# A change to a kernel

A Trainium2 kernel in raw Bass. Each change is traced through the code before it is run; then its result is given, and at the end why.

## The inputs

The reference program's inputs, by name, type and shape:

~~~text
r_dense_features: float32 [512, 128]
ids: int32 [512, 26]
tbl_0: float32 [125000, 128]
tbl_1: float32 [1250, 128]
tbl_2: float32 [1250, 128]
tbl_3: float32 [12500, 128]
tbl_4: float32 [1250, 128]
tbl_5: float32 [12500, 128]
tbl_6: float32 [12500, 128]
tbl_7: float32 [1000, 128]
tbl_8: float32 [1250, 128]
tbl_9: float32 [1250, 128]
tbl_10: float32 [12500, 128]
tbl_11: float32 [1250, 128]
tbl_12: float32 [12500, 128]
tbl_13: float32 [12500, 128]
tbl_14: float32 [1000, 128]
tbl_15: float32 [12500, 128]
tbl_16: float32 [1250, 128]
tbl_17: float32 [1000, 128]
tbl_18: float32 [1250, 128]
tbl_19: float32 [1000, 128]
tbl_20: float32 [1000, 128]
tbl_21: float32 [12500, 128]
tbl_22: float32 [1000, 128]
tbl_23: float32 [1000, 128]
tbl_24: float32 [1000, 128]
tbl_25: float32 [1000, 128]
W_top1: float32 [607, 512]
b_top1: float32 [512]
W_top2: float32 [512, 256]
b_top2: float32 [256]
W_top3: float32 [256, 1]
~~~

## The kernel

This version passes the check below.

~~~python
import concourse.bass as bass
from concourse import mybir
from contextlib import ExitStack
BATCH = 512
D = 128
P = 128
ROWS = [125000, 1250, 1250, 12500, 1250, 12500, 12500, 1000, 1250, 1250, 12500, 1250, 12500,
        12500, 1000, 12500, 1250, 1000, 1250, 1000, 1000, 12500, 1000, 1000, 1000, 1000]
NUM_SPARSE = len(ROWS)
F = NUM_SPARSE + 1
H1, H2 = 512, 256
NT = BATCH // P
ONE_HOT = [7, 14, 17, 19, 20, 22, 23, 24]
GATHERED = [i for i in range(NUM_SPARSE) if i not in ONE_HOT]
ORDER = [0] + [i + 1 for i in ONE_HOT + GATHERED]
G0 = 1 + len(ONE_HOT)
KR = 125
C = ROWS[ONE_HOT[0]] // KR
GROUPS = [GATHERED[i:i + 4] for i in range(0, len(GATHERED), 4)]
NG = len(GATHERED)
AFTER_QUARTER = [[[0, 1], [2], [3, 4], []], [[0], [1], [2], []]]
Q = 32
SLOTS = 6
FOLDED = F - 1 - P // Q * SLOTS
G1 = 1 + FOLDED
NQ = 4
QS = P // NQ
PAIR = 2 * P
PARTS = SLOTS + 1
TABLE_RING = 3
SPLIT_RING = 3
OH_RING = 6
EARLY = list(range(len(ONE_HOT) % TABLE_RING * C * D // H1, (len(ONE_HOT) % TABLE_RING + 1) * C * D // H1))
LATE = [c for c in range(SLOTS) if c not in EARLY]
W1_ORDER = [SLOTS] + EARLY + LATE
ACT_CHUNKS = [[C - 1] if k % 2 == 0 else [3, C - 1] for k in range(len(ONE_HOT))]
def made_by_act(k, c):
    return sum(map(len, ACT_CHUNKS[:k])) + len([i for i in ACT_CHUNKS[k] if i < c])
def made_by_dve(k, c):
    return C * k + c - made_by_act(k, c)
def pair_rows():
    row = D
    for a in range(F):
        for b in range(a + 1, F):
            f, g = sorted((ORDER.index(a), ORDER.index(b)))
            if g < G1:
                yield F + f, g - 1, row
            else:
                yield Q * ((g - G1) // SLOTS) + f, (g - G1) % SLOTS, row
            row += 1
def dlrm_tower(nc, dense_t, idx_dram, oh_ids, tables, w1_dram, wd_dram, b1_dram, w2_dram, b2_dram, w3_dram, out):
    fp32 = mybir.dt.float32
    f32r = mybir.dt.float32r
    i32 = mybir.dt.int32
    ALU = mybir.AluOpType
    ACT = mybir.ActivationFunctionType
    ctx = ExitStack()
    with ctx:
        def sb(name, shape, dt=fp32):
            return ctx.enter_context(nc.sbuf_tensor(name, shape, dt))
        def sem(name):
            return ctx.enter_context(nc.semaphore(name))
        idx = sb("idx", [P, NT, NUM_SPARSE], i32)
        rows = sb("rows", [P, 2, NG, D])
        space = sb("space", [P, PARTS * H1])
        table = space[:, 0:TABLE_RING * C * D].rearrange("p (r n) -> p r n", r=TABLE_RING)
        w1 = space[:, :].rearrange("p (c n) -> p c n", c=PARTS)
        table_hi = sb("table_hi", [P, SPLIT_RING, C * D], f32r)
        table_lo = sb("table_lo", [P, SPLIT_RING, C * D], f32r)
        ids_all = sb("ids_all", [P, TABLE_RING, BATCH], i32)
        square = sb("square", [P, BATCH])
        one = sb("one", [P, 1])
        one_hot = sb("one_hot", [P, OH_RING, BATCH], f32r)
        row_no_i = sb("row_no_i", [P, C], i32)
        row_no = sb("row_no", [P, C])
        minus_row_no = sb("minus_row_no", [P, C])
        ident = sb("ident", [P, P])
        e_t = sb("e_t", [D, BATCH, Q])
        dense = sb("dense", [D, BATCH])
        dense_hi = sb("dense_hi", [D, BATCH], f32r)
        dense_lo = sb("dense_lo", [D, BATCH], f32r)
        z = sb("z", [P, SLOTS, P])
        z_hi = sb("z_hi", [P, SLOTS, PAIR], f32r)
        z_lo = sb("z_lo", [P, SLOTS, PAIR], f32r)
        w1_hi = sb("w1_hi", [P, PARTS, H1], f32r)
        w1_lo = sb("w1_lo", [P, PARTS, H1], f32r)
        w2 = sb("w2", [P, H1 // P, H2])
        w3 = sb("w3", [P, H2 // P])
        b1 = sb("b1", [P, H1 // P])
        b2 = sb("b2", [P, H2 // P])
        h1 = sb("h1", [P, H1 // P, PAIR])
        h2 = square[:, :].rearrange("p (m b) -> p m b", m=H2 // P)
        y = sb("y", [1, BATCH])
        ps = ctx.enter_context(nc.psum_tensor("ps", [P, 8 * 512], fp32))
        bank = ps[:, :].rearrange("p (k n) -> p k n", k=8)
        gram = ps[:, :].rearrange("p (k t n) -> p k t n", k=4, n=P)
        l1_bank = [4, 5, 0, 1]
        idx_in = sem("idx_in")
        dense_in = sem("dense_in")
        ids_in = [sem(f"ids_in{i}") for i in range(TABLE_RING)]
        table_in = [[sem(f"table_in{i}_{h}") for h in range(2)] for i in range(TABLE_RING)]
        w_in = sem("w_in")
        wd_in = sem("wd_in")
        w1_early = sem("w1_early")
        w1_late = sem("w1_late")
        rows_in = [[sem(f"rows_in{t}_{q}") for q in range(len(GROUPS))] for t in range(NT)]
        cleared = sem("cleared")
        ident_ready = sem("ident_ready")
        iota_ready = sem("iota_ready")
        row_no_ready = sem("row_no_ready")
        pad_ready = sem("pad_ready")
        z_cleared = sem("z_cleared")
        copies_ready = sem("copies_ready")
        folded_act = sem("folded_act")
        folded_dve = sem("folded_dve")
        dense_ready = sem("dense_ready")
        dense_hi_ready = sem("dense_hi_ready")
        dense_lo_ready = sem("dense_lo_ready")
        w1_summed = sem("w1_summed")
        w1_hi_ready = sem("w1_hi_ready")
        w1_lo_ready = sem("w1_lo_ready")
        hi_ready = sem("hi_ready")
        lo_ready = sem("lo_ready")
        squared = sem("squared")
        one_hot_dve = sem("one_hot_dve")
        one_hot_act = sem("one_hot_act")
        one_hot_used = sem("one_hot_used")
        transposed = sem("transposed")
        table_kept = sem("table_kept")
        kept_act = sem("kept_act")
        kept_dve = sem("kept_dve")
        gram_done = sem("gram_done")
        z_act = sem("z_act")
        z_dve = sem("z_dve")
        z_hi_act = sem("z_hi_act")
        z_hi_dve = sem("z_hi_dve")
        z_lo_ready = sem("z_lo_ready")
        h1_done = sem("h1_done")
        h1_act = sem("h1_act")
        h1_dve = sem("h1_dve")
        h2_done = sem("h2_done")
        h2_act = sem("h2_act")
        h2_dve = sem("h2_dve")
        y_done = sem("y_done")
        y_kept = sem("y_kept")
        stored = sem("stored")
        def half_cols(h):
            return slice(h * C // 2 * D, (h + 1) * C // 2 * D)
        def wait_groups(eng, n):
            eng.wait_ge(kept_act, (n + 1) // 2)
            if n >= 2:
                eng.wait_ge(kept_dve, n // 2)
        def group_places(t, q):
            f = G0 + 4 * q
            return e_t[:, t * P:(t + 1) * P, f:f + len(GROUPS[q])].rearrange("p b f -> p f b")
        def group_bank(t, q):
            k = q if t == 0 else 6 + (t * len(GROUPS) + q) % 2
            return bank[:, k, 0:P * len(GROUPS[q])].rearrange("p (f b) -> p f b", b=P)
        def take_interactions(copy, eng, folded, t, q, quadrants):
            i = NQ * t + q
            two_banks = gram[:, i % (2 * NQ) % 3, :, :]
            def take(s, j, rows, g0, n):
                b0 = QS * q + s
                return copy(z[Q * j:Q * j + rows, 0:n, b0:b0 + QS - 3:4].rearrange("p c t -> p t c"),
                            two_banks[Q * s:Q * s + rows, :, F * s + g0:F * s + g0 + n])
            for s in quadrants:
                take(s, 0, Q, 1, FOLDED).then_inc(folded, 1)
            for s in quadrants:
                for j in range(1, 4):
                    take(s, j, Q, G1 + SLOTS * j, SLOTS)
            if i == 0:
                eng.wait_ge(z_cleared, 1)
            eng.wait_ge(folded, len(quadrants) * (i + 1))
            for s in quadrants:
                last = take(s, 0, F, G1, SLOTS)
            return last
        def z_quarter(array, t, q, s0, s1):
            b0 = QS * q + (0 if array is z else t % 2 * P)
            return array[:, :, b0:b0 + QS].rearrange("p c (g s) -> p c g s", s=4)[:, :, :, s0:s1]
        block = ctx.enter_context(nc.Block())
        @block.sync
        def _(sp):
            sp.dma_start(idx[:], idx_dram).then_inc(idx_in, 16)
            for k, f in enumerate(ONE_HOT):
                slot = k % TABLE_RING
                src = tables[f].rearrange("(p c) d -> p (c d)", p=KR)
                if k >= TABLE_RING:
                    sp.wait_ge(one_hot_dve, made_by_dve(k - TABLE_RING + 1, 0))
                    sp.wait_ge(one_hot_act, made_by_act(k - TABLE_RING + 1, 0))
                sp.dma_start(ids_all[:, slot, :], oh_ids[k:k + 1, :].partition_broadcast(P)).then_inc(ids_in[slot], 16)
                if k >= TABLE_RING:
                    sp.wait_ge(hi_ready, 2 * (k - TABLE_RING + 1))
                    sp.wait_ge(lo_ready, 2 * (k - TABLE_RING + 1))
                for h in range(2):
                    cols = half_cols(h)
                    sp.dma_start(table[0:112, slot, cols], src[0:112, cols]).then_inc(table_in[slot][h], 16)
                    sp.dma_start(table[112:KR, slot, cols], src[112:KR, cols]).then_inc(table_in[slot][h], 16)
                if k == 0:
                    sp.dma_start(dense[:], dense_t).then_inc(dense_in, 16)
            sp.dma_start(w2[:], w2_dram).then_inc(w_in, 16)
            sp.dma_start(w3[:], w3_dram).then_inc(w_in, 16)
            sp.dma_start(b1[:], b1_dram).then_inc(w_in, 16)
            sp.dma_start(b2[:], b2_dram).then_inc(w_in, 16)
            sp.dma_start(w1[:, SLOTS, :], wd_dram[0]).then_inc(wd_in, 16)
            sp.dma_start(h1[:, 0:2, :].rearrange("p n b -> p (n b)"), wd_dram[1]).then_inc(wd_in, 16)
            sp.wait_ge(hi_ready, 2 * (len(ONE_HOT) - 2))
            sp.wait_ge(lo_ready, 2 * (len(ONE_HOT) - 2))
            sp.dma_start(w1[:, EARLY[0]:EARLY[-1] + 1, :], w1_dram[:, EARLY[0]:EARLY[-1] + 1, :]).then_inc(w1_early, 16)
            sp.wait_ge(hi_ready, 2 * len(ONE_HOT))
            sp.wait_ge(lo_ready, 2 * len(ONE_HOT))
            sp.dma_start(w1[:, LATE[0]:LATE[-1] + 1, :], w1_dram[:, LATE[0]:LATE[-1] + 1, :]).then_inc(w1_late, 16)
            sp.wait_ge(y_kept, NT // 2)
            sp.dma_start(out, y[:]).then_inc(stored, 16)
            sp.wait_ge(stored, 16)
        @block.gpsimd
        def _(pool):
            nc.gpsimd.iota(row_no_i[:], pattern=[[1, C]], base=0, channel_multiplier=C).then_inc(iota_ready, 1)
            nc.gpsimd.memset(ident[:], 0.0).then_inc(cleared, 1)
            pool.wait_ge(cleared, 1)
            nc.gpsimd.affine_select(out=ident[:], in_=ident[:], compare_op=ALU.not_equal, fill=1.0, base=0,
                                    pattern=[[-1, P]], channel_multiplier=1).then_inc(ident_ready, 1)
            pool.wait_ge(idx_in, 16)
            for t in range(NT):
                for n, f in enumerate(GATHERED):
                    if t >= 2 and n % 4 == 0:
                        pool.wait_ge(transposed, (t - 2) * len(GROUPS) + n // 4 + 1)
                    nc.gpsimd.indirect_dma_start(
                        out=rows[:, t % 2, n, :], out_offset=None, in_=tables[f],
                        in_offset=bass.IndirectOffsetOnAxis(ap=idx[:, t, f:f + 1], axis=0),
                    ).then_inc(rows_in[t][n // 4], 16)
        @block.vector
        def _(dve):
            nc.vector.memset(e_t[:, :, F + FOLDED:Q], 0.0).then_inc(pad_ready, 1)
            nc.vector.memset(z[0:Q, FOLDED:SLOTS, :], 0.0).then_inc(z_cleared, 1)
            dve.wait_ge(iota_ready, 1)
            nc.vector.tensor_copy(row_no[:], row_no_i[:]).then_inc(row_no_ready, 1)
            nc.vector.tensor_scalar(minus_row_no[:], row_no_i[:], -1.0, None, ALU.mult).then_inc(row_no_ready, 1)
            nc.vector.memset(one[:], 1.0).then_inc(row_no_ready, 1)
            dve.wait_ge(row_no_ready, 3)
            def table_rest(k, h):
                cols = half_cols(h)
                dve.wait_ge(hi_ready, 2 * k + h + 1)
                if k >= SPLIT_RING:
                    dve.wait_ge(one_hot_used, C * (k - SPLIT_RING + 1))
                nc.vector.tensor_tensor(table_lo[0:KR, k % SPLIT_RING, cols], table[0:KR, k % TABLE_RING, cols],
                                        table_hi[0:KR, k % SPLIT_RING, cols].bitcast(fp32), ALU.subtract
                                        ).then_inc(lo_ready, 1)
            for k in range(len(ONE_HOT)):
                for c in range(C):
                    if k == 0 and c == 2:
                        table_rest(0, 0)
                    if c == 3:
                        table_rest(k, 1)
                    if c == C - 1 and k + 1 < len(ONE_HOT):
                        table_rest(k + 1, 0)
                    if c in ACT_CHUNKS[k]:
                        continue
                    if c == 0:
                        dve.wait_ge(ids_in[k % TABLE_RING], 16 * (k // TABLE_RING + 1))
                    n = C * k + c
                    if n >= OH_RING:
                        dve.wait_ge(one_hot_used, n - OH_RING + 1)
                    nc.vector.tensor_scalar(one_hot[0:KR, n % OH_RING, :], ids_all[0:KR, k % TABLE_RING, :],
                                            row_no[0:KR, c:c + 1], None, ALU.is_equal).then_inc(one_hot_dve, 1)
            def keep_groups(t, qs):
                for q in qs:
                    n = t * len(GROUPS) + q
                    if n % 2:
                        dve.wait_ge(transposed, n + 1)
                        nc.vector.tensor_copy(group_places(t, q), group_bank(t, q)).then_inc(kept_dve, 1)
            def z_rest(i):
                def quarter(array):
                    return z_quarter(array, i // NQ, i % NQ, 0, 4)
                dve.wait_ge(z_hi_dve, i + 1)
                dve.wait_ge(z_hi_act, i + 1)
                nc.vector.tensor_tensor(quarter(z_lo), quarter(z), quarter(z_hi).bitcast(fp32), ALU.subtract
                                        ).then_inc(z_lo_ready, 1)
            keep_groups(0, range(len(GROUPS)))
            dve.wait_ge(dense_hi_ready, 1)
            nc.vector.tensor_tensor(dense_lo[:], dense[:], dense_hi[:].bitcast(fp32), ALU.subtract
                                    ).then_inc(dense_lo_ready, 1)
            dve.wait_ge(wd_in, 32)
            nc.vector.tensor_tensor(w1[:, SLOTS, :], w1[:, SLOTS, :], h1[:, 0:2, :].rearrange("p n b -> p (n b)"),
                                    ALU.add).then_inc(w1_summed, 1)
            def weights_rest(i):
                c = W1_ORDER[i]
                dve.wait_ge(w1_hi_ready, i + 1)
                nc.vector.tensor_tensor(w1_lo[:, c, :], w1[:, c, :], w1_hi[:, c, :].bitcast(fp32),
                                        ALU.subtract).then_inc(w1_lo_ready, 1)
            for i in range(1 + len(EARLY)):
                weights_rest(i)
            for t in range(NT):
                for q in range(NQ):
                    i = NQ * t + q
                    dve.wait_ge(gram_done, i + 1)
                    if i >= NQ:
                        dve.wait_ge(z_lo_ready, i - NQ + 1)
                    take_interactions(nc.vector.tensor_copy, dve, folded_dve, t, q, (0, 1)).then_inc(z_dve, 1)
                    dve.wait_ge(z_dve, i + 1)
                    nc.vector.tensor_copy(z_quarter(z_hi, t, q, 0, 2), z_quarter(z, t, q, 0, 2)).then_inc(z_hi_dve, 1)
                    if t < NT - 1:
                        keep_groups(t + 1, AFTER_QUARTER[t % 2][q])
                    if q or t % 2:
                        z_rest(i - 1)
                    if q == NQ - 1 and t % 2:
                        z_rest(i)
                    if 1 <= i < PARTS - len(EARLY):
                        weights_rest(i + len(EARLY))
                if t % 2 == 0:
                    continue
                u = t // 2
                if u == 0:
                    dve.wait_ge(w_in, 16 * 4)
                for n in (1, 3):
                    dve.wait_ge(h1_done, 4 * u + n + 1)
                    nc.vector.tensor_scalar(h1[:, n, :], bank[:, l1_bank[n], 0:PAIR], b1[:, n:n + 1], 0.0,
                                            ALU.add, ALU.max).then_inc(h1_dve, 1)
                if t < NT - 1:
                    keep_groups(t + 1, range(3, len(GROUPS)))
                dve.wait_ge(h2_done, 2 * u + 2)
                nc.vector.tensor_scalar(h2[:, 1, :], bank[:, 3, 0:PAIR], b2[:, 1:2], 0.0, ALU.add, ALU.max
                                        ).then_inc(h2_dve, 1)
        @block.scalar
        def _(act):
            def keep_table(k):
                act.wait_ge(one_hot_used, C * (k + 1))
                nc.scalar.copy(e_t[:, :, 1 + k], bank[:, 6 + k % 2, :]).then_inc(table_kept, 1)
            def round_table(k, h):
                cols = half_cols(h)
                act.wait_ge(table_in[k % TABLE_RING][h], 32 * (k // TABLE_RING + 1))
                if k >= SPLIT_RING:
                    act.wait_ge(one_hot_used, C * (k - SPLIT_RING + 1))
                nc.scalar.copy(table_hi[0:KR, k % SPLIT_RING, cols], table[0:KR, k % TABLE_RING, cols]
                               ).then_inc(hi_ready, 1)
            def make_one_hot(k, c, half):
                made = made_by_act(k, c)
                if c == ACT_CHUNKS[k][0]:
                    act.wait_ge(ids_in[k % TABLE_RING], 16 * (k // TABLE_RING + 1))
                if made:
                    act.wait_ge(one_hot_act, made)
                nc.scalar.activation(square[0:KR, :], ids_all[0:KR, k % TABLE_RING, :], ACT.Square,
                                     bias=minus_row_no[0:KR, c:c + 1]).then_inc(squared, 1)
                if k + 1 < len(ONE_HOT):
                    for h in half:
                        round_table(k + 1, h)
                n = C * k + c
                if n >= OH_RING:
                    act.wait_ge(one_hot_used, n - OH_RING + 1)
                act.wait_ge(squared, made + 1)
                nc.scalar.activation(one_hot[0:KR, n % OH_RING, :], square[0:KR, :], ACT.Relu,
                                     bias=one[0:KR, :], scale=-2.0).then_inc(one_hot_act, 1)
            round_table(0, 0)
            round_table(0, 1)
            act.wait_ge(row_no_ready, 3)
            for k in range(len(ONE_HOT)):
                halves = [[0, 1]] if len(ACT_CHUNKS[k]) == 1 else [[0], [1]]
                for c, half in zip(ACT_CHUNKS[k], halves):
                    make_one_hot(k, c, half)
                if k >= 1:
                    keep_table(k - 1)
                if k == 2:
                    act.wait_ge(dense_in, 16)
                    nc.scalar.copy(e_t[:, :, 0], dense[:]).then_inc(dense_ready, 1)
                    nc.scalar.copy(e_t[:, :, F], dense[:]).then_inc(copies_ready, 1)
                if k == 4:
                    nc.scalar.copy(dense_hi[:], dense[:]).then_inc(dense_hi_ready, 1)
                    act.wait_ge(table_kept, 1)
                    nc.scalar.copy(e_t[:, :, F + 1], e_t[:, :, 1]).then_inc(copies_ready, 1)
            def keep_groups(t, qs):
                for q in qs:
                    n = t * len(GROUPS) + q
                    if n % 2 == 0:
                        act.wait_ge(transposed, n + 1)
                        nc.scalar.copy(group_places(t, q), group_bank(t, q)).then_inc(kept_act, 1)
            keep_groups(0, range(len(GROUPS)))
            keep_table(len(ONE_HOT) - 1)
            def round_weights(i):
                if i == 0:
                    act.wait_ge(w1_summed, 1)
                if i == 1:
                    act.wait_ge(w1_early, 16)
                if i == 1 + len(EARLY):
                    act.wait_ge(w1_late, 16)
                c = W1_ORDER[i]
                nc.scalar.copy(w1_hi[:, c, :], w1[:, c, :]).then_inc(w1_hi_ready, 1)
            for i in range(1 + len(EARLY)):
                round_weights(i)
            for t in range(NT):
                for q in range(NQ):
                    i = NQ * t + q
                    act.wait_ge(gram_done, i + 1)
                    if i >= NQ:
                        act.wait_ge(z_lo_ready, i - NQ + 1)
                    take_interactions(nc.scalar.copy, act, folded_act, t, q, (2, 3)).then_inc(z_act, 1)
                    act.wait_ge(z_act, i + 1)
                    nc.scalar.copy(z_quarter(z_hi, t, q, 2, 4), z_quarter(z, t, q, 2, 4)).then_inc(z_hi_act, 1)
                    if t < NT - 1:
                        keep_groups(t + 1, AFTER_QUARTER[t % 2][q])
                    if i + 1 + len(EARLY) < PARTS:
                        round_weights(i + 1 + len(EARLY))
                if t % 2 == 0:
                    continue
                u = t // 2
                if u == 0:
                    act.wait_ge(w_in, 16 * 4)
                for n in (0, 2):
                    act.wait_ge(h1_done, 4 * u + n + 1)
                    nc.scalar.activation(h1[:, n, :], bank[:, l1_bank[n], 0:PAIR], ACT.Relu, bias=b1[:, n:n + 1]
                                         ).then_inc(h1_act, 1)
                if t < NT - 1:
                    keep_groups(t + 1, range(3, len(GROUPS)))
                act.wait_ge(h2_done, 2 * u + 1)
                nc.scalar.activation(h2[:, 0, :], bank[:, 2, 0:PAIR], ACT.Relu, bias=b2[:, 0:1]).then_inc(h2_act, 1)
                act.wait_ge(y_done, u + 1)
                nc.scalar.copy(y[:, u * PAIR:(u + 1) * PAIR], bank[0:1, 2, PAIR:2 * PAIR]).then_inc(y_kept, 1)
        @block.tensor
        def _(pe):
            def transpose_groups(t, qs):
                for q in qs:
                    n = t * len(GROUPS) + q
                    pe.wait_ge(rows_in[t][q], 16 * len(GROUPS[q]))
                    if n >= len(GROUPS) + 2:
                        wait_groups(pe, n - 1)
                    for i in range(len(GROUPS[q])):
                        last = nc.tensor.transpose(group_bank(t, q)[:, i, :], rows[:, t % 2, 4 * q + i, :], ident[:])
                    last.then_inc(transposed, 1)
            pe.wait_ge(ident_ready, 1)
            n = 0
            for k in range(len(ONE_HOT)):
                q = k - len(ONE_HOT) + len(GROUPS)
                if q >= 0:
                    transpose_groups(0, [q])
                if k >= 2:
                    pe.wait_ge(table_kept, k - 1)
                for c in range(C):
                    if c in (0, C // 2):
                        pe.wait_ge(hi_ready, 2 * k + int(c > 0) + 1)
                        pe.wait_ge(lo_ready, 2 * k + int(c > 0) + 1)
                    if c in ACT_CHUNKS[k]:
                        pe.wait_ge(one_hot_act, made_by_act(k, c) + 1)
                    else:
                        pe.wait_ge(one_hot_dve, made_by_dve(k, c) + 1)
                    rows_c = slice(c * D, (c + 1) * D)
                    nc.tensor.matmul(bank[:, 6 + k % 2, :], table_hi[0:KR, k % SPLIT_RING, rows_c],
                                     one_hot[0:KR, n % OH_RING, :], start=c == 0, stop=False)
                    nc.tensor.matmul(bank[:, 6 + k % 2, :], table_lo[0:KR, k % SPLIT_RING, rows_c],
                                     one_hot[0:KR, n % OH_RING, :], start=False, stop=c == C - 1
                                     ).then_inc(one_hot_used, 1)
                    n += 1
            for t in range(NT):
                u = t // 2
                wait_groups(pe, (t + 1) * len(GROUPS))
                if t == 0:
                    pe.wait_ge(pad_ready, 1)
                    pe.wait_ge(dense_ready, 1)
                    pe.wait_ge(copies_ready, FOLDED)
                    pe.wait_ge(table_kept, len(ONE_HOT))
                for q in range(NQ):
                    i = t % 2 * NQ + q
                    if i >= 3:
                        pe.wait_ge(z_act, NQ * t + q - 2)
                        pe.wait_ge(z_dve, NQ * t + q - 2)
                    elif i == 1 and u:
                        pe.wait_ge(y_kept, u)
                    for g in range(QS // 4):
                        b0 = t * P + q * QS + 4 * g
                        last = nc.tensor.matmul(gram[:, i % 3, g, 0:4 * F],
                                                e_t[:, b0:b0 + 4, :].rearrange("p s f -> p (s f)"),
                                                e_t[:, b0:b0 + 4, 0:F], start=True, stop=True)
                    last.then_inc(gram_done, 1)
                    if t < NT - 1:
                        transpose_groups(t + 1, AFTER_QUARTER[t % 2][q])
                if t % 2 == 0:
                    continue
                cols = slice(u * PAIR, (u + 1) * PAIR)
                def layer1(n, weights, part, x, start=False, stop=False):
                    return nc.tensor.matmul(bank[:, l1_bank[n], 0:PAIR], weights[:, part, n * P:(n + 1) * P], x,
                                            start=start, stop=stop)
                if u == 0:
                    pe.wait_ge(dense_lo_ready, 1)
                    pe.wait_ge(w1_hi_ready, 1)
                    pe.wait_ge(w1_lo_ready, 1)
                for n in range(H1 // P):
                    if n % 2 == 0:
                        pe.wait_ge(z_act, NQ * t + 2 + n // 2)
                        pe.wait_ge(z_dve, NQ * t + 2 + n // 2)
                    layer1(n, w1_hi, SLOTS, dense_hi[:, cols], start=True)
                    layer1(n, w1_hi, SLOTS, dense_lo[:, cols])
                    layer1(n, w1_lo, SLOTS, dense_hi[:, cols])
                if u == 0:
                    pe.wait_ge(w1_hi_ready, PARTS)
                    pe.wait_ge(w1_lo_ready, PARTS)
                pe.wait_ge(z_hi_act, NQ * (t + 1))
                pe.wait_ge(z_hi_dve, NQ * (t + 1))
                for n in range(H1 // P):
                    for c in range(SLOTS):
                        layer1(n, w1_hi, c, z_hi[:, c, :])
                        layer1(n, w1_lo, c, z_hi[:, c, :])
                    if n == 0:
                        pe.wait_ge(z_lo_ready, NQ * (t + 1))
                    for c in range(SLOTS):
                        last = layer1(n, w1_hi, c, z_lo[:, c, :], stop=c == SLOTS - 1)
                    last.then_inc(h1_done, 1)
                if t < NT - 1:
                    transpose_groups(t + 1, range(3, len(GROUPS)))
                for m in range(H2 // P):
                    for n in range(H1 // P):
                        if m == 0:
                            if n % 2 == 0:
                                pe.wait_ge(h1_act, 2 * u + n // 2 + 1)
                            else:
                                pe.wait_ge(h1_dve, 2 * u + n // 2 + 1)
                        last = nc.tensor.matmul(bank[:, 2 + m, 0:PAIR], w2[:, n, m * P:(m + 1) * P], h1[:, n, :],
                                                start=n == 0, stop=n == H1 // P - 1)
                    last.then_inc(h2_done, 1)
                y_row = bank[0:1, 2, PAIR:2 * PAIR]
                pe.wait_ge(h2_act, u + 1)
                nc.tensor.matmul(y_row, w3[:, 0:1], h2[:, 0, :], start=True, stop=False)
                pe.wait_ge(h2_dve, u + 1)
                nc.tensor.matmul(y_row, w3[:, 1:2], h2[:, 1, :], start=False, stop=True).then_inc(y_done, 1)
def kernel(**inputs):
    import numpy as np
    import concourse.bacc as bacc
    from concourse.bass_utils import run_bass_kernel_spmd
    ids = np.asarray(inputs["ids"])
    w1 = np.asarray(inputs["W_top1"])
    pairs = D + F * (F - 1) // 2
    w1_laid = np.zeros((P, SLOTS, H1), w1.dtype)
    for p, c, row in pair_rows():
        w1_laid[p, c] = w1[row]
    laid_out = {
        "dense_t": np.asarray(inputs["r_dense_features"]).T,
        "idx": ids.reshape(NT, P, NUM_SPARSE).transpose(1, 0, 2),
        "oh_ids": ids.T[ONE_HOT],
        "w1": w1_laid,
        "wd": np.stack([w1[0:D], w1[pairs:pairs + D]]),
        "b1": np.asarray(inputs["b_top1"]).reshape(H1 // P, P).T,
        "w2": np.asarray(inputs["W_top2"]).reshape(H1 // P, P, H2).transpose(1, 0, 2),
        "b2": np.asarray(inputs["b_top2"]).reshape(H2 // P, P).T,
        "w3": np.asarray(inputs["W_top3"]).reshape(H2 // P, P).T,
    }
    laid_out.update({f"tbl_{i}": inputs[f"tbl_{i}"] for i in range(NUM_SPARSE)})
    nc = bacc.Bacc("TRN2", target_bir_lowering=False, num_devices=1)
    arrays, dram = {}, {}
    for name, a in laid_out.items():
        a = np.ascontiguousarray(a)
        arrays[f"in_{name}"] = a
        dram[name] = nc.dram_tensor(f"in_{name}", a.shape, mybir.dt.from_np(a.dtype), kind="ExternalInput").ap()
    out = nc.dram_tensor("out_y", (1, BATCH), mybir.dt.float32, kind="ExternalOutput").ap()
    dlrm_tower(nc, dram["dense_t"], dram["idx"], dram["oh_ids"], [dram[f"tbl_{i}"] for i in range(NUM_SPARSE)],
               dram["w1"], dram["wd"], dram["b1"], dram["w2"], dram["b2"], dram["w3"], out)
    result = run_bass_kernel_spmd(nc, [arrays], core_ids=[0])
    return result.results[0]["out_y"].reshape(BATCH, 1)
~~~

## The check

Each version is built for the chip and then run in the instruction-level simulator with its race detector on. The run must end, and the outputs must be finite and agree with the reference within bounds. A version can fail by a data race, a semaphore race, a deadlock, NaN or inf, wrong values, a read of memory that it has not written, or a refusal by the build. The simulator fills memory that was never written with NaN and refuses most reads of bytes that still belong to an earlier tile.

## Change 1, to the kernel above

~~~diff
--- before.py
+++ after.py
@@ -89,6 +89,10 @@
         b1 = sb("b1", [P, H1 // P])
         b2 = sb("b2", [P, H2 // P])
         h1 = sb("h1", [P, H1 // P, PAIR])
+        w2_hi = table_hi[:, 0, :].rearrange("p (n m) -> p n m", n=H1 // P)
+        w2_lo = table_lo[:, 0, :].rearrange("p (n m) -> p n m", n=H1 // P)
+        h1_hi = table_hi[:, 1, :].rearrange("p (n b) -> p n b", n=H1 // P)
+        h1_lo = table_lo[:, 1, :].rearrange("p (n b) -> p n b", n=H1 // P)
         h2 = square[:, :].rearrange("p (m b) -> p m b", m=H2 // P)
         y = sb("y", [1, BATCH])
         ps = ctx.enter_context(nc.psum_tensor("ps", [P, 8 * 512], fp32))
@@ -136,8 +140,11 @@
         z_hi_dve = sem("z_hi_dve")
         z_lo_ready = sem("z_lo_ready")
         h1_done = sem("h1_done")
-        h1_act = sem("h1_act")
-        h1_dve = sem("h1_dve")
+        h1_ready = sem("h1_ready")
+        h1_hi_ready = sem("h1_hi_ready")
+        h1_lo_ready = sem("h1_lo_ready")
+        w2_hi_ready = sem("w2_hi_ready")
+        w2_lo_ready = sem("w2_lo_ready")
         h2_done = sem("h2_done")
         h2_act = sem("h2_act")
         h2_dve = sem("h2_dve")
@@ -311,10 +318,17 @@
                 u = t // 2
                 if u == 0:
                     dve.wait_ge(w_in, 16 * 4)
-                for n in (1, 3):
+                    dve.wait_ge(w2_hi_ready, 1)
+                    nc.vector.tensor_tensor(w2_lo[:], w2[:], w2_hi[:].bitcast(fp32), ALU.subtract
+                                            ).then_inc(w2_lo_ready, 1)
+                for n in range(H1 // P):
                     dve.wait_ge(h1_done, 4 * u + n + 1)
+                    dve.wait_ge(h1_hi_ready, 4 * u + n + 1)
                     nc.vector.tensor_scalar(h1[:, n, :], bank[:, l1_bank[n], 0:PAIR], b1[:, n:n + 1], 0.0,
-                                            ALU.add, ALU.max).then_inc(h1_dve, 1)
+                                            ALU.add, ALU.max).then_inc(h1_ready, 1)
+                    dve.wait_ge(h1_ready, 4 * u + n + 1)
+                    nc.vector.tensor_tensor(h1_lo[:, n, :], h1[:, n, :], h1_hi[:, n, :].bitcast(fp32), ALU.subtract
+                                            ).then_inc(h1_lo_ready, 1)
                 if t < NT - 1:
                     keep_groups(t + 1, range(3, len(GROUPS)))
                 dve.wait_ge(h2_done, 2 * u + 2)
@@ -403,10 +417,11 @@
                 u = t // 2
                 if u == 0:
                     act.wait_ge(w_in, 16 * 4)
-                for n in (0, 2):
+                    nc.scalar.copy(w2_hi[:], w2[:]).then_inc(w2_hi_ready, 1)
+                for n in range(H1 // P):
                     act.wait_ge(h1_done, 4 * u + n + 1)
-                    nc.scalar.activation(h1[:, n, :], bank[:, l1_bank[n], 0:PAIR], ACT.Relu, bias=b1[:, n:n + 1]
-                                         ).then_inc(h1_act, 1)
+                    nc.scalar.activation(h1_hi[:, n, :], bank[:, l1_bank[n], 0:PAIR], ACT.Relu, bias=b1[:, n:n + 1]
+                                         ).then_inc(h1_hi_ready, 1)
                 if t < NT - 1:
                     keep_groups(t + 1, range(3, len(GROUPS)))
                 act.wait_ge(h2_done, 2 * u + 1)
@@ -503,16 +518,21 @@
                     last.then_inc(h1_done, 1)
                 if t < NT - 1:
                     transpose_groups(t + 1, range(3, len(GROUPS)))
-                for m in range(H2 // P):
-                    for n in range(H1 // P):
-                        if m == 0:
-                            if n % 2 == 0:
-                                pe.wait_ge(h1_act, 2 * u + n // 2 + 1)
-                            else:
-                                pe.wait_ge(h1_dve, 2 * u + n // 2 + 1)
-                        last = nc.tensor.matmul(bank[:, 2 + m, 0:PAIR], w2[:, n, m * P:(m + 1) * P], h1[:, n, :],
-                                                start=n == 0, stop=n == H1 // P - 1)
-                    last.then_inc(h2_done, 1)
+                if u == 0:
+                    pe.wait_ge(w2_hi_ready, 1)
+                    pe.wait_ge(w2_lo_ready, 1)
+                for n in range(H1 // P):
+                    pe.wait_ge(h1_hi_ready, 4 * u + n + 1)
+                    pe.wait_ge(h1_lo_ready, 4 * u + n + 1)
+                    for m in range(H2 // P):
+                        h2_sum = bank[:, 2 + m, 0:PAIR]
+                        m_cols = slice(m * P, (m + 1) * P)
+                        nc.tensor.matmul(h2_sum, w2_hi[:, n, m_cols], h1_hi[:, n, :], start=n == 0, stop=False)
+                        nc.tensor.matmul(h2_sum, w2_lo[:, n, m_cols], h1_hi[:, n, :], start=False, stop=False)
+                        last = nc.tensor.matmul(h2_sum, w2_hi[:, n, m_cols], h1_lo[:, n, :], start=False,
+                                                stop=n == H1 // P - 1)
+                        if n == H1 // P - 1:
+                            last.then_inc(h2_done, 1)
                 y_row = bank[0:1, 2, PAIR:2 * PAIR]
                 pe.wait_ge(h2_act, u + 1)
                 nc.tensor.matmul(y_row, w3[:, 0:1], h2[:, 0, :], start=True, stop=False)
~~~

### Trace

1. Hunks in order.
 - Views: `w2_hi`/`w2_lo` are slot 0 of `table_hi`/`table_lo`, and `h1_hi`/`h1_lo` are slot 1. No new allocation.
 - Semaphores: `h1_act` and `h1_dve` go; `h1_ready`, `h1_hi_ready`, `h1_lo_ready`, `w2_hi_ready` and `w2_lo_ready` arrive.
 - Vector: makes `w2_lo` once; for all four n writes `h1`, then `h1_lo`.
 - Scalar: makes `w2_hi` once; for all four n writes `h1_hi` from banks 4, 5, 0, 1.
 - Tensor: layer 2 becomes three f32r products per (n, m), n outermost, into banks 2 and 3.

2. Shapes. C = 1000/125 = 8, so a slot holds C*D = 1024 words. `w2` is [128, 4, 256] = 1024 words, and `h1` is [128, 4, 256] with PAIR = 256. Both rearranges divide evenly by 4, and `m_cols` stays within 256. Each product has K = 128, M = 128 and N = 256, inside one 2 KiB bank. Both operands are f32r. `w2_hi[:].bitcast(fp32)` keeps element size and strides, and all inputs start at partition 0, so the differing-quadrant hazard of the two-input Vector operation does not arise.

3. Are slots 0 and 1 free when the new writes land? Eight tables with a ring of 3 put k = 0, 3, 6 in slot 0 and k = 1, 4, 7 in slot 1. Readers are the Tensor products of k = 6 and 7 and Vector's `table_rest`. Scalar runs `keep_table(len(ONE_HOT) - 1)` before its tile loop, and that waits `one_hot_used` at 64, the count after the last product. Each of those products followed waits on `hi_ready` and `lo_ready`, so the subtractions are finished too. `w2_hi` and `h1_hi` are therefore ordered after every old access.

4. For `table_lo`, Vector first waits `w2_hi_ready` at 1. That increment comes from Scalar after its wait for 64, so the old reads and writes of both `table_lo` slots precede `w2_lo` and `h1_lo`.

5. Who writes the new operands before the first read? `w2` arrives by DMA; `w_in` has four DMAs of 16, and both engines wait for 64, the full total. Scalar writes all 1024 words of `w2_hi` on 128 partitions, and Vector all of `w2_lo`. Tensor waits `w2_hi_ready` and `w2_lo_ready` at 1. The rows 125 to 127, never filled by tables, are thus filled here. `w3` is read by Tensor without its own wait, but `h2_act` comes from Scalar after `w_in`; closed.

6. PSUM sharing of the layer 1 banks: both Scalar and Vector now read the same bank for the same n. The Trainium skill's PSUM page says even two readers in one bank and quadrant collide. For u = 0, n = 0: Scalar waits `h1_done` 1, reads bank 4 and increments `h1_hi_ready`; Vector waits `h1_hi_ready` 1 before reading bank 4. At n = 1 Scalar is in bank 5 while Vector may be in 4; n = 2 gives bank 0, n = 3 bank 1. For u = 1, n = 3 the waits are 8 and 8. Scalar reads bank 1 first, Vector after. No overlap in one bank.

7. Same-engine dependence on Vector: `h1` is written and then read by the subtraction. The Vector page says the automatic DRAIN after each DVE op does not make this safe; `dve.wait_ge(h1_ready, 4 * u + n + 1)` stands between, and the writer increments `h1_ready` itself. The counts run 1 to 4 and 5 to 8, with one incrementing engine.

8. Is `h1[:, 0:2]` still in use as the `wd` scratch? Vector's sum reads it and increments `w1_summed`; Scalar waits on that before `w1_hi_ready` 1, and Vector waits on that in `weights_rest(0)`. The read is finished long before `h1` is overwritten.

9. Reuse at u = 1. Does Scalar's `h1_hi` write overtake u = 0 reads? Its `h2_done` wait of 1 alone would leave bank 3's last products open. However, it also waits `h1_done` 5, and before that `y_done` 1, whose product follows `h2_dve` 1, which follows `h2_done` 2. All twelve products per m are then done. Vector's `h1_lo` and `h1` writes follow its own `h2_done` 2; those products followed `h1_lo_ready` 4, so the earlier read of `h1` is complete as well.

10. Layer 2 accumulation. At n = 0 each of banks 2 and 3 gets one `start=True`; the interleaved groups are in different banks, so neither clears the other's written bits. The stop and increment are at n = 3: m = 0 first raises `h2_done` to 2u + 1, then m = 1 to 2u + 2. Matmuls complete in program order according to the TensorE page, so Scalar's wait still means bank 2 and Vector's bank 3. `y_row` also uses bank 2, with start, but only after `h2_act`.

11. Banks 2 and 3 last held Gram quarter i = 7 (7 % 3 = 1). Tensor waited `z_hi_act` and `z_hi_dve` at 4(t+1) = 8, each issued after its engine's `z_act`/`z_dve` wait, so those banks are empty.

12. Removed waits `h1_act`/`h1_dve` also guarded banks 0, 1, 4, 5 for the next Gram at t = 2. The replacement at n = 3 waits `h1_hi_ready` 4 and `h1_lo_ready` 4. The latter follows Vector's wait on `h1_ready` 4, so both readers have left all four banks. Bank 3's reader is covered by `h2_dve`, bank 2's by `y_kept`.

13. Can the new cross-engine waits cycle? Vector finishes `z_rest(7)` before waiting `w2_hi_ready`, so Tensor's `z_lo_ready` 8 can be met. Scalar needs at most `z_lo_ready` 4 at i = 7, then copies `w2`. Scalar's h1 loop needs only `h1_done`; Vector's needs Scalar's. Tensor's transposes of groups 3 and 4 at t = 2 have n = 13 and 14 and wait for 12 and 13 kept groups; 0 to 12 were kept before or inside the quarter loop. For u = 1 no transposes follow. The chain runs one way.

14. Values. hi·hi, lo·hi and hi·lo omit only lo·lo, the split used in layer 1. `h1_hi` is relu of the same sum with the same bias, and `h1_lo` is the remainder of Vector's full fp32 value. Results stay finite and near the former fp32 ones.

15. Weighing: no fault was found. The riskiest new access is Vector reading a layer 1 bank that Scalar also reads; `dve.wait_ge(h1_hi_ready, 4 * u + n + 1)` closes it. Reuse of table slots is closed by `act.wait_ge(one_hot_used, C * (k + 1))` at k = 7. The forecast is that the check will pass.

Verdict before the run: it passes the check (chance of passing: 94 in 100).

### Result

The version passed the check.

## Why change 1 passed

A near version failed with a data race:

~~~text
PsumBankConflict: PSUM bank conflict (core 0): Activation READ(ps) and the earlier DVE READ(ps) both use PSUM bank 4, partitions 0-31, and nothing orders them: the earlier instruction is DVE instruction #186 and engine Activation is only synchronized with DVE instructions through #184.
[cut]
~~~

From that version to this one:

~~~diff
--- before.py
+++ after.py
@@ -324,8 +324,8 @@
                 for n in range(H1 // P):
                     dve.wait_ge(h1_done, 4 * u + n + 1)
+                    dve.wait_ge(h1_hi_ready, 4 * u + n + 1)
                     nc.vector.tensor_scalar(h1[:, n, :], bank[:, l1_bank[n], 0:PAIR], b1[:, n:n + 1], 0.0,
                                             ALU.add, ALU.max).then_inc(h1_ready, 1)
                     dve.wait_ge(h1_ready, 4 * u + n + 1)
-                    dve.wait_ge(h1_hi_ready, 4 * u + n + 1)
                     nc.vector.tensor_tensor(h1_lo[:, n, :], h1[:, n, :], h1_hi[:, n, :].bitcast(fp32), ALU.subtract
                                             ).then_inc(h1_lo_ready, 1)
~~~

It could most easily have broken where both engines now read every layer 1 bank. Scalar's `ACT.Relu` activation and Vector's `tensor_scalar` take the same `bank[:, l1_bank[n], 0:PAIR]`. Earlier, Scalar had n = 0, 2 and Vector n = 1, 3, so these reads used different banks.

`dve.wait_ge(h1_hi_ready, 4 * u + n + 1)` now stands before `tensor_scalar`. Scalar's activation raises that semaphore on completion, so Vector enters the bank only after Scalar has read it. At n = 1 Scalar may be in bank 5 while Vector is in bank 4.

In the near version that wait stood after `tensor_scalar`. Both engines waited only on `h1_done` before reading, and nothing ordered the reads. The message reports an Activation read and an earlier DVE read of bank 4, partitions 0-31. Bank 4 is `l1_bank[0]`, so the pair is likely n = 0; the message does not name the lines or the trip. Moving the wait is the only difference.

The deciding rule is in the Trainium skill's PSUM page and the message alike: two engines may not use one bank and quadrant at once, reads against reads included. On a chip the page gives `PSUM_COLLISION` and mostly wrong data; the near version there is not run.

The trace in hindsight. The forecast was right. Step 6 decided it: it asked whether Scalar and Vector read one bank together and closed that with the `h1_hi_ready` wait placed before Vector's read, the line the near version lacks there. The recounts hold: `one_hot_used` reaches 64, twelve products per m, n = 13 and 14 for the late transposes, and 7 % 3 = 1 for banks 2 and 3. The pass settles, for the simulator, the doubts over reuse of table slots 0 and 1, the interleaved layer 2 groups, and the cross-engine waits; it settles nothing about the chip. No step rested on left-out lines.

To carry over. When a change makes Scalar and Vector both read a PSUM bank and quadrant that one of them alone read before, check that a semaphore wait orders the two reads themselves, not just the later use of their results.
